# Expert-bias path: top-k weights summed before the transpose, block-diagonal b2 matmul, scratch re-aliasing and reordered second-layer combine

A Trainium2 kernel in raw Bass, reviewed for correctness before it was run.

## The reference

~~~python
import numpy as np
import jax
import jax.numpy as jnp
def _softmax(x, axis=-1):
    return jax.nn.softmax(x, axis=axis)
def _gelu(x):
    return jax.nn.gelu(x, approximate=True)
def _silu(x):
    return jax.nn.silu(x)
def _sigmoid(x):
    return jax.nn.sigmoid(x)
def _layernorm(x, axis=-1, eps=1e-05):
    m = jnp.mean(x, axis=axis, keepdims=True)
    v = jnp.var(x, axis=axis, keepdims=True)
    return (x - m) / jnp.sqrt(v + eps)
def _scatter_add(tgt, idx, src, axis=0):
    return tgt.at[idx].add(src)
def _segment_sum(src, seg, n):
    return jax.ops.segment_sum(src, seg, n)
kernel_name = 'mk_macaron_d1_jaxref_r8_ffa20f'
def setup_inputs(seed: int=0):
    np.random.seed(seed)
    _w = jnp.asarray
    def _L0_attn_setup():
        import jax, jax.numpy as jnp
        import numpy as np
        B, S, E, H = (2, 256, 128, 16)
        D = E // H
        key = jax.random.key(seed)
        ks = jax.random.split(key, 8)
        hidden_states = jax.random.normal(ks[0], (B, S, E), dtype=jnp.float32)
        Wq = jax.random.normal(ks[1], (E, E), dtype=jnp.float32) * 0.02
        Wk = jax.random.normal(ks[2], (E, E), dtype=jnp.float32) * 0.02
        Wv = jax.random.normal(ks[3], (E, E), dtype=jnp.float32) * 0.02
        bq = jnp.zeros((E,), jnp.float32)
        bk = jnp.zeros((E,), jnp.float32)
        bv = jnp.zeros((E,), jnp.float32)
        eye = jnp.eye(E, dtype=jnp.float32)
        Wfq = eye + jax.random.normal(ks[4], (E, E), dtype=jnp.float32) * 0.02
        Wfk = eye + jax.random.normal(ks[5], (E, E), dtype=jnp.float32) * 0.02
        bfq = jnp.zeros((E,), jnp.float32)
        bfk = jnp.zeros((E,), jnp.float32)
        return dict(hidden_states=hidden_states, Wq=Wq, bq=bq, Wk=Wk, bk=bk, Wv=Wv, bv=bv, Wfq=Wfq, bfq=bfq, Wfk=Wfk, bfk=bfk)
    _L0_attn_in = _L0_attn_setup()
    def _L0_ffn_setup():
        import jax, jax.numpy as jnp
        import numpy as np
        E = 32
        K = 4
        H = 128
        F = 128
        LIMIT = 7.0
        ALPHA = 1.702
        EPS = 1e-05
        def _rmsnorm(x, scale):
            t = x * jax.lax.rsqrt(jnp.mean(x * x, axis=-1, keepdims=True) + EPS)
            return t * scale
        def _swiglu(h):
            glu = jnp.minimum(h[..., ::2], LIMIT)
            lin = jnp.clip(h[..., 1::2], -LIMIT, LIMIT)
            return glu * jax.nn.sigmoid(ALPHA * glu) * (lin + 1.0)
        key = jax.random.key(seed)
        ks = jax.random.split(key, 8)
        B, S = (1, 128)
        x = jax.random.normal(ks[0], (B, S, H), dtype=jnp.float32)
        norm_scale = jnp.ones((H,), dtype=jnp.float32)
        gate_w = jax.random.normal(ks[1], (E, H), dtype=jnp.float32) * 0.02
        gate_b = jnp.zeros((E,), dtype=jnp.float32)
        w1 = jax.random.normal(ks[2], (E, 2 * F, H), dtype=jnp.float32) * 0.02
        b1 = jnp.zeros((E, 2 * F), dtype=jnp.float32)
        w2 = jax.random.normal(ks[3], (E, H, F), dtype=jnp.float32) * 0.02
        b2 = jnp.zeros((E, H), dtype=jnp.float32)
        return {'x': x, 'norm_scale': norm_scale, 'gate_w': gate_w, 'gate_b': gate_b, 'w1': w1, 'b1': b1, 'w2': w2, 'b2': b2}
    _L0_ffn_in = _L0_ffn_setup()
    _d = {'L0_attn_hidden_states': _L0_attn_in['hidden_states'], 'L0_attn_Wq': _L0_attn_in['Wq'], 'L0_attn_bq': _L0_attn_in['bq'], 'L0_attn_Wk': _L0_attn_in['Wk'], 'L0_attn_bk': _L0_attn_in['bk'], 'L0_attn_Wv': _L0_attn_in['Wv'], 'L0_attn_bv': _L0_attn_in['bv'], 'L0_attn_Wfq': _L0_attn_in['Wfq'], 'L0_attn_bfq': _L0_attn_in['bfq'], 'L0_attn_Wfk': _L0_attn_in['Wfk'], 'L0_attn_bfk': _L0_attn_in['bfk'], 'L0_ffn_norm_scale': _L0_ffn_in['norm_scale'], 'L0_ffn_gate_w': _L0_ffn_in['gate_w'], 'L0_ffn_gate_b': _L0_ffn_in['gate_b'], 'L0_ffn_w1': _L0_ffn_in['w1'], 'L0_ffn_b1': _L0_ffn_in['b1'], 'L0_ffn_w2': _L0_ffn_in['w2'], 'L0_ffn_b2': _L0_ffn_in['b2']}
    _x0 = _d['L0_attn_hidden_states']
    _d['L0_attn_hidden_states'] = jax.random.normal(jax.random.fold_in(jax.random.key(seed), 1), (16, 256, 128), dtype=_x0.dtype)
    del _x0
    return _d
def reference(L0_attn_hidden_states, L0_attn_Wq, L0_attn_bq, L0_attn_Wk, L0_attn_bk, L0_attn_Wv, L0_attn_bv, L0_attn_Wfq, L0_attn_bfq, L0_attn_Wfk, L0_attn_bfk, L0_ffn_norm_scale, L0_ffn_gate_w, L0_ffn_gate_b, L0_ffn_w1, L0_ffn_b1, L0_ffn_w2, L0_ffn_b2):
    def _L0_attn_ref(hidden_states, Wq, bq, Wk, bk, Wv, bv, Wfq, bfq, Wfk, bfk):
        import jax, jax.numpy as jnp
        import numpy as np
        B, S, E, H = (2, 256, 128, 16)
        D = E // H
        b, s, e = hidden_states.shape
        d = e // H
        q = jax.nn.softmax((hidden_states @ Wq.T + bq) @ Wfq.T + bfq, axis=-1)
        k = jax.nn.softmax((hidden_states @ Wk.T + bk) @ Wfk.T + bfk, axis=-1)
        v = hidden_states @ Wv.T + bv
        split = lambda t: t.reshape(b, s, H, d).transpose(0, 2, 1, 3)
        q, k, v = (split(q), split(k), split(v))
        scores = jnp.einsum('bhsd,bhtd->bhst', q, k)
        probs = scores / jnp.sum(scores, axis=-1, keepdims=True)
        ctx = jnp.einsum('bhst,bhtd->bhsd', probs, v)
        return ctx.transpose(0, 2, 1, 3).reshape(b, s, e)
    def _L0_ffn_ref(x, norm_scale, gate_w, gate_b, w1, b1, w2, b2):
        import jax, jax.numpy as jnp
        import numpy as np
        E = 32
        K = 4
        H = 128
        F = 128
        LIMIT = 7.0
        ALPHA = 1.702
        EPS = 1e-05
        def _rmsnorm(x, scale):
            t = x * jax.lax.rsqrt(jnp.mean(x * x, axis=-1, keepdims=True) + EPS)
            return t * scale
        def _swiglu(h):
            glu = jnp.minimum(h[..., ::2], LIMIT)
            lin = jnp.clip(h[..., 1::2], -LIMIT, LIMIT)
            return glu * jax.nn.sigmoid(ALPHA * glu) * (lin + 1.0)
        B, S, _ = x.shape
        t = _rmsnorm(x, norm_scale)
        g = t @ gate_w.T + gate_b
        tf = t.reshape(-1, H)
        gf = g.reshape(-1, E)
        T = tf.shape[0]
        vals, idx = jax.lax.top_k(gf, K)
        w = jax.nn.softmax(vals, axis=-1)
        combine = jnp.zeros((T, E), dtype=tf.dtype).at[jnp.arange(T)[:, None], idx].add(w)
        h1 = jnp.einsum('th,efh->tef', tf, w1) + b1
        h = _swiglu(h1)
        hw = h * combine[:, :, None]
        out = jnp.einsum('tef,ehf->th', hw, w2) + combine @ b2
        return x + out.reshape(B, S, H)
    x = L0_attn_hidden_states
    x = x + 0.5 * _L0_ffn_ref(_layernorm(x, axis=-1), L0_ffn_norm_scale, L0_ffn_gate_w, L0_ffn_gate_b, L0_ffn_w1, L0_ffn_b1, L0_ffn_w2, L0_ffn_b2)
    x = x + _L0_attn_ref(_layernorm(x, axis=-1), L0_attn_Wq, L0_attn_bq, L0_attn_Wk, L0_attn_bk, L0_attn_Wv, L0_attn_bv, L0_attn_Wfq, L0_attn_bfq, L0_attn_Wfk, L0_attn_bfk)
    x = x + 0.5 * _L0_ffn_ref(_layernorm(x, axis=-1), L0_ffn_norm_scale, L0_ffn_gate_w, L0_ffn_gate_b, L0_ffn_w1, L0_ffn_b1, L0_ffn_w2, L0_ffn_b2)
    return x
_drawn_inputs = setup_inputs
def setup_inputs(seed=0):
    import zlib
    import numpy as np
    out = dict(_drawn_inputs(seed))
    spreads = {'L0_attn_bq': (0.0, 0.1),
     'L0_attn_bk': (0.0, 0.1),
     'L0_attn_bv': (0.0, 0.1),
     'L0_attn_bfq': (0.0, 0.1),
     'L0_attn_bfk': (0.0, 0.1),
     'L0_ffn_norm_scale': (1.0, 0.2),
     'L0_ffn_gate_b': (0.0, 0.1),
     'L0_ffn_b1': (0.0, 0.1),
     'L0_ffn_b2': (0.0, 0.1)}
    factors = {}
    for name, (base, spread) in spreads.items():
        noise = np.random.default_rng([zlib.crc32(name.encode()), seed]).standard_normal(out[name].shape)
        drawn = base * np.exp(spread * noise) if base else spread * noise
        out[name] = jnp.asarray(drawn.astype(out[name].dtype))
    for name, factor in factors.items():
        out[name] = (out[name] * factor).astype(out[name].dtype)
    return out
~~~

## The kernel before

This version passed the check below.

Parts that the change does not touch are left out, as marked.

~~~python
from contextlib import ExitStack
import concourse.bass as bass
from concourse import mybir
P = 128
H = 128
NTOK = 4096
NTILE = NTOK // P
NCHUNK = 2
CT = NTILE // NCHUNK
NE = 32
TOPK = 4
PAIRS = CT * TOPK
GT = 4
EW = 3 * H
ST = -(-(CT * TOPK + NE - 1) // (2 * GT)) * 2 * GT
NG = ST // GT
GW = GT * H
SLOTS = ST * P
NB = CT // 2
NHEAD = 16
HD = H // NHEAD
EPS = 1e-5
LIMIT = 7.0
NPHASE = 2 * NCHUNK
NRG = CT // GT
CG = 4
NCG = CT // CG
KVW = H + NHEAD
NGF = NCHUNK * NG
SCALAR_TILES = [t for t in range(CT) if t % GT < GT // 2]
VECTOR_TILES = [t for t in range(CT) if t % GT >= GT // 2]
COMB_A = NG + 4
CTA = 10
COMB_B = 2
CTB = 4
DENSE = 1
ROUTED = (CT, CT, CT - DENSE, CT - DENSE)
SUMMED = [TOPK * sum(ROUTED[:ph]) for ph in range(NPHASE + 1)]
TD = CT - DENSE
TILES = [n * TOPK + NE - 1 for n in ROUTED[::NCHUNK]]
GROUPS = [-(-n // GT) for n in TILES]
STORE_LAG = 6
XBUF = 4
NIDLE = 18
NIDLE_E = (36, 34)
ALU = mybir.AluOpType
ACT = mybir.ActivationFunctionType
# ... lines 48 to 52 left out
X_AXIS = mybir.AxisListType.X
# ... lines 54 to 69 left out
def build(nc, x, wq, bq, wk, bk, wvT, bv, wfqT, bfq, wfkT, bfk,
          nscale, gwT, gate_b, w12T, b1, b2, out, xs, ys):
    with ExitStack() as ctx:
        def sb(name, shape, dt=F32):
            return ctx.enter_context(nc.sbuf_tensor(name, shape, dt))
        def sem(name):
            return ctx.enter_context(nc.semaphore(name))
        X = sb("X", [P, NTILE * H])
        U = sb("U", [P, CT * H])
        planes = sb("planes", [P, NTILE * 2 * H], U16)
        W = sb("W", [P, NE * EW])
        YG = sb("YG", [P, PAIRS, H])
        xP = sb("xP", [P, XBUF, 2 * GW], U16)
        xT = sb("xT", [P, 2, GW])
        lin = sb("lin", [P, 2, GW])
        swish = sb("swish", [P, 2, GW])
        hid = sb("hid", [P, 2, GW])
        hidT = sb("hidT", [P, 2, GW])
        yrow = sb("yrow", [P, 2, GW])
        cap = sb("cap", [P, 1])
        denseT = sb("denseT", [P, NCHUNK * P])
        dense_w = sb("dense_w", [P, NCHUNK, NE])
        ident = sb("ident", [P, P])
        centre = sb("centre", [P, P])
        overH = sb("overH", [3, P], BF16)
        before = sb("before", [P, P], BF16)
        ones = sb("ones", [P, P], BF16)
        parts_on = sb("parts_on", [96, P], BF16)
        expert_no = sb("expert_no", [P, NE], BF16)
        slot_no = sb("slot_no", [NE, ST])
        steps128 = sb("steps128", [NE, CT])
# ... lines 101 to 156 left out
        wtop = sb("wtop", [P, NCHUNK * PAIRS])
        arow = lin
        aT = hidT[:, 0].rearrange("p (s n) -> p s n", s=2)
        nmax = sb("nmax", [P, 2, 4])
        esm = swish[:].rearrange("p s (a h) -> p s a h", a=4)
        ssum = sb("ssum", [P, 2, 4])
        vext = sb("vext", [P, 2, 2, H + 2])
        qT = hidT[:, 1].rearrange("p (s n) -> p s n", s=2)
        kvd = sb("kvd", [P, 2, KVW])
        weightsT = [[swish[:].rearrange("p s n -> p (s n)"), hid[:].rearrange("p s n -> p (s n)")],
                    [xT[:].rearrange("p s n -> p (s n)"), hidT[:].rearrange("p s n -> p (s n)")]]
        drec = sb("drec", [P, 2, NHEAD])
        DW = NCHUNK * P
        dswish, dlin, dhid, dhidT = (a[:, :, 0:DW] for a in (swish, lin, hid, hidT))
        diag = xP[:, 0:2, :].bitcast(F32)[:, :, 0:DW]
        PS = ctx.enter_context(nc.psum_tensor("PS", [P, 8, 512], F32))
        TP = [PS[:, 0, :], PS[:, 1, :]]
        H1 = [PS[:, 2:4, :].rearrange("p a n -> p (a n)"), PS[:, 4:6, :].rearrange("p a n -> p (a n)")]
        HT = [PS[:, 0, :], PS[:, 6, :]]
        YP = [PS[:, 7, :], PS[:, 1, :]]
        LOG = [PS[:, 2, 0:GT * NE], PS[:, 5, 0:GT * NE]]
        RANK = PS[:, 3, :]
        CNT = PS[0:NE, 4, 0:1]
        SPAN = PS[0:NE, 4, 2:3]
        BASE = PS[:, 4, 4:4 + NE]
        EID = PS[0:1, 4, 64:64 + ST]
        EXPERT = PS[:, 7, 384:384 + NE]
        WTOP = [PS[:, 5, 256 + c * PAIRS:256 + (c + 1) * PAIRS] for c in range(NCHUNK)]
        DH1 = [PS[:, 4, :], PS[:, 5, :]]
        DHT = [PS[:, 7, 0:DW], PS[:, 2, 0:DW]]
        DY = PS[:, 0:2, 0:H]
        KV = PS[:, 6, 0:H + 2]
        CTX = PS[:, 7, 0:2 * KVW].rearrange("p (a n) -> p a n", a=2)
        x_loaded = [sem(f"x_loaded{g}") for g in range(NRG)]
        x_rest_loaded = sem("x_rest_loaded")
        router_loaded = sem("router_loaded")
        b_loaded = sem("b_loaded")
# ... lines 194 to 202 left out
        stats_done = [sem(f"stats_done{c}") for c in range(NCHUNK)]
        var_ready = sem("var_ready")
        std_ready = sem("std_ready")
        norm_ready = sem("norm_ready")
        u_done = sem("u_done")
        u2_done = sem("u2_done")
        res_ready = sem("res_ready")
        base_done = sem("base_done")
        weighted = sem("weighted")
        b2_turned = sem("b2_turned")
        b2_copied = sem("b2_copied")
        b2_done = sem("b2_done")
        b2_added = sem("b2_added")
        uT_done = sem("uT_done")
        tT_done = sem("tT_done")
        logits_done = sem("logits_done")
        top_done = sem("top_done")
        topi_done = sem("topi_done")
        dlog_ready = sem("dlog_ready")
# ... lines 222 to 230 left out
        route_done = sem("route_done")
        scattered = [sem(f"scattered{c}") for c in range(NCHUNK)]
        xrow_loaded = [sem(f"xrow_loaded{b}") for b in range(XBUF)]
        turned = sem("turned")
        xT_ready = sem("xT_ready")
        xT_half_ready = sem("xT_half_ready")
        h1_ready = sem("h1_ready")
        y_ready = sem("y_ready")
        denseT_ready = sem("denseT_ready")
        dense_w_ready = sem("dense_w_ready")
        dh1_ready = sem("dh1_ready")
        dswish_ready = sem("dswish_ready")
        dlin_ready = sem("dlin_ready")
        dhid_ready = sem("dhid_ready")
        diag_ready = sem("diag_ready")
        dturned = sem("dturned")
        dhidT_ready = sem("dhidT_ready")
        dy_done = sem("dy_done")
        dense_added = sem("dense_added")
# ... lines 250 to 287 left out
        ZN = 8 * H
        zero = YG[:, 0:8, :].rearrange("p (o a) h -> p o (a h)", o=1)
        ZW = PAIRS // 2 * H
        NZ = SLOTS * H // (P * ZW)
        assert NZ * P * ZW == SLOTS * H
        NROUTER, NB12, NATTN, NW = 3, 3 + TOPK, 7 + 3, 1
        NCONST = 20
# ... lines 295 to 312 left out
        def _(sp):
# ... lines 314 to 322 left out
            for k in range(TOPK):
                sp.dma_start(b2_s[NE * k:NE * k + NE, :], b2).then_inc(b_loaded, 16)
            sp.wait_ge(zero_ready, 1)
            for c in range(NCHUNK):
# ... lines 327 to 337 left out
                    sp.dma_start(qkvW[:, 2 * H:3 * H], wvT).then_inc(attn_loaded, 16)
                    sp.dma_start(bqk_s[:, 0:1], bq).then_inc(attn_loaded, 16)
                    sp.dma_start(bqk_s[:, 1:2], bk).then_inc(attn_loaded, 16)
                    for n, src in enumerate((bfq, bfk, bv)):
                        sp.dma_start(abias_f[:, n * H:(n + 1) * H], src.partition_broadcast(96)).then_inc(attn_loaded, 16)
                    sp.wait_ge(bias_ready, 2)
                    for q in range(3):
                        sp.dma_start(b1_3[q:q + 1, :].rearrange("o (e n) -> o e n", n=2 * H),
                                     b1_p[NE * q:NE * q + NE, :]).then_inc(b1_spread, 16)
            def experts(f):
                def load(c, k, b):
                    wait_count(sp, xT_ready, k + (f * NGF + c * NG - XBUF + 1))
                    wait_count(sp, xT_half_ready, k + (f * NGF + c * NG - XBUF + 1))
                    sp.dma_start_transpose(xP[:, b, :].rearrange("p (w n) -> p w n", w=2),
                                           xs_v[c][bass.ds(k, 1)].rearrange("g r n -> (g r) n"))\
                        .then_inc(xrow_loaded[b], 16)
                def store(c, k, r):
                    if isinstance(k, int) and k >= GROUPS[f]:
                        return
# ... lines 357 to 377 left out
            for c in range(NCHUNK):
                for g in range(NCG):
                    first, stop = g * CG, min((g + 1) * CG, TD)
                    if c and g == NCG - 1:
                        stop -= 1
                    sp.wait_ge(b2_added, NCHUNK + c + 1)
                    sp.wait_ge(combined, SUMMED[NCHUNK + c] + TOPK * stop)
                    t = c * CT + first
                    sp.dma_start(out_v[c * NCG + g][:, 0:stop - first],
                                 X[:, t * H:(t + stop - first) * H].rearrange("p (t h) -> p t h", h=H)).then_inc(out_stored, 16)
                    if c and g == NCG - 2:
                        sp.wait_ge(dense_added, 1)
                        for d in range(NCHUNK):
                            t = d * CT + TD
                            sp.dma_start(out_v[t // CG][:, t % CG], X[:, t * H:(t + 1) * H]).then_inc(out_stored, 16)
            sp.wait_ge(combined, SUMMED[NPHASE])
            t = CT + TD - 1
            sp.dma_start(out_v[t // CG][:, t % CG], X[:, t * H:(t + 1) * H]).then_inc(out_stored, 16)
            sp.wait_ge(out_stored, 16 * (NCHUNK * NCG + NCHUNK + 1))
        @block.gpsimd
        def _(pool):
# ... lines 399 to 469 left out
            def keep_to_front(i):
                if 20 <= i < 32 and (i - 20) % 3 == 0:
                    pool.wait_ge(mask_ready, NRG + (i - 20) // 3 + 1)
                elif i == 31:
                    pool.wait_ge(counted, NCHUNK)
                elif i == 33:
                    pool.wait_ge(based, 2 * NCHUNK)
                elif i == 35:
                    pool.wait_ge(fold_done, 1)
                elif 36 <= i < 36 + NE // 2:
                    pool.wait_ge(w_ready, i - 35)
                elif i == 54:
                    pool.wait_ge(b2_copied, 2)
                elif i == 58:
                    pool.wait_ge(b2_done, 1)
                elif i == 61:
                    pool.wait_ge(b2_added, 1)
            def keep_to_attention(c, i):
                ph = NCHUNK + c
                k, part = divmod((i - 9 - 2 * c) * 355 // 100, 10)
                if 0 <= k <= NB + 1 and part < 4:
                    pool.wait_ge(qkv_turned, c * (NB + 2) + k + 1)
                elif 2 <= k <= NB + 2:
                    pool.wait_ge(ctx_kv_done, c * (NB + 1) + k - 1)
                elif i == 47 or i == 49:
                    pool.wait_ge(logits_done, ph * NRG + (i - 45) // 2)
                elif 53 <= i < 53 + 2 * NRG and i % 2:
                    pool.wait_ge(mask_ready, ph * NRG + (i - 51) // 2)
                elif i == 61:
                    pool.wait_ge(counted, ph + 1)
            def keep_to_b2(i):
                if i == 16:
                    pool.wait_ge(b2_copied, 4 * NCHUNK)
                elif i == 20 or i == 24:
                    pool.wait_ge(b2_done, NCHUNK + (i - 16) // 4)
            def keep_to_dense(i):
                keep_to_b2(i)
                if i > 25 and i % 2:
                    pool.wait_ge(dhid_ready, (i - 21) // 2)
            def scatter(ph):
                c = ph % NCHUNK
                pool.wait_ge(rows_ready, CT * ph + (GT if ph else 1))
                if ph < NCHUNK:
                    pool.wait_ge(filled[c], 16 * NZ)
# ... lines 514 to 532 left out
            def gather(ph):
# ... lines 534 to 539 left out
                for t in range(ROUTED[ph]):
                    if ph and t % CG == 0:
                        pool.wait_ge(combined, SUMMED[ph - 1] + TOPK * min(t + CG, ROUTED[ph - 1]))
                    wait_count(pool, gathered[t % 2], 16 * TOPK * tiles_gathered(ph, t))
                    for k in range(TOPK):
# ... lines 545 to 551 left out
                        pool.indirect_dma_start(
                            out=YG[:, t * TOPK + k, :], out_offset=None,
                            in_=ys[c], in_offset=bass.IndirectOffsetOnAxis(ap=row[:, i:i + 1], axis=0),
                        ).then_inc(last_gathered if ph == NPHASE - 1 and (t, k) == (TD - 1, TOPK - 1)
                                   else gathered[t % 2], 16)
            for f in range(2):
# ... lines 558 to 562 left out
        def _(act):
# ... lines 564 to 567 left out
            def route(ph, n):
# ... lines 569 to 581 left out
                for q in range(NRG):
                    Q = ph * NRG + q
# ... lines 584 to 672 left out
            def attention(c, n):
# ... lines 674 to 682 left out
                def step(k, r, m):
# ... lines 684 to 686 left out
                    if live(k, 0, NB):
                        act.wait_ge(qkv_turned, k + (a0 + 1))
                        a.activation(aT[:, r, :], PS[:, 0, 0:2 * H], ACT.Copy).then_inc(aT_ready, 1)
                    if live(k, 2, NB):
                        act.wait_ge(qkv_turned, k + (a0 + 1))
                        wait_count(act, ctx_kv_done, k + (b0 - 2))
                        a.activation(qT[:, r, :], PS[:, 1, 0:2 * H], ACT.Copy).then_inc(qT_ready, 1)
                    if live(k, 1, NB):
                        act.wait_ge(nmax_ready, k + n0)
                        wait_count(act, ctx_kv_done, k + (b0 - 2))
                        for i in range(4):
                            a.activation(esm[:, s, i, :], PS[:, 2 + 2 * s + i // 2, (i % 2) * H:(i % 2 + 1) * H], ACT.Exp,
                                         bias=nmax[:, s, i:i + 1], accum_out=ssum[:, s, i:i + 1]).then_inc(esm_ready, 1)
                    if c == 0 and live(k, 1, NB):
                        act.wait_ge(srec_ready, k + n0)
# ... lines 702 to 706 left out
            for c in range(NCHUNK):
                route(c, c)
            def shifted_w1(k, r, m):
                act.wait_ge(shift_done, k + 1)
                a.activation(w1_pair(k), TP[r].rearrange("p (e n) -> p e n", e=2), ACT.Copy).then_inc(w_ready, 1)
            sweep(act, 0, NE // 2, 0, shifted_w1)
            def add_b2(f):
                for c in range(NCHUNK):
                    act.wait_ge(b2_turned, f * NCHUNK + c + 1)
                    for i in range(2):
                        a.activation(weightsT[c][i], PS[:, 2 * i:2 * i + 2, :].rearrange("p b n -> p (b n)"), ACT.Copy)\
                            .then_inc(b2_copied, 1)
            add_b2(0)
            act.wait_ge(b2_done, NCHUNK)
            experts(0)
            for c in range(NCHUNK):
                attention(c, NCHUNK + 2 * c)
                route(NCHUNK + c, NCHUNK + 2 * c + 1)
            experts(1)
            add_b2(1)
            def dense_step(e, r):
# ... lines 728 to 734 left out
                if live(e, 2, NE):
                    act.wait_ge(dturned, e - 1)
                    wait_count(act, dy_done, e - 3)
                    a.activation(dhidT[:, r, :], DHT[r], ACT.Copy).then_inc(dhidT_ready, 1)
                if live(e, 0, NE):
                    wait_count(act, dturned, e - 1)
                    for c in range(NCHUNK):
                        a.activation(diag[:, r, c * P:(c + 1) * P], ident[:], ACT.Copy,
                                     scale=dense_w[:, c, bass.ds(e, 1)]).then_inc(diag_ready, 1)
            act.wait_ge(dense_w_ready, NCHUNK)
            sweep(act, 4, NE, 3, dense_body(dense_step))
        @block.vector
        def _(dve):
            v = nc.vector
            linked = [0]
            def link(ins):
                linked[0] += 1
                ins.then_inc(chain, 1)
                dve.wait_ge(chain, linked[0])
# ... lines 754 to 771 left out
            def route(ph, n, between=None):
                c = ph % NCHUNK
                normalise(c, 1 if ph < NCHUNK else 3, n, slice(CT, 2 * CT))
                link(v.tensor_scalar(bscale[:], rs[:, 0:CT], 0.5, 1.0, ALU.mult, ALU.add))
                v.scalar_tensor_tensor(bshift[:], sum2[:], -0.25, rs[:, 0:CT], ALU.mult, ALU.mult).then_inc(res_ready, 1)
                dve.wait_ge(norm_ready, n + 1)
                wait_count(dve, uT_done, NRG * ph)
                wait_count(dve, planes_ready, NRG * ph)
                for t in VECTOR_TILES:
                    i = (c * CT + t) * H
                    v.tensor_scalar(U[:, t * H:(t + 1) * H], X[:, i:i + H], rs[:, CT + t:CT + t + 1], nshift[:, t:t + 1],
                                    ALU.mult, ALU.add).then_inc(u2_done, 1)
                if between:
                    between()
# ... lines 786 to 790 left out
                for q in range(NRG):
                    Q = ph * NRG + q
# ... lines 793 to 907 left out
            class Combine:
                def __init__(self, t, r, m, c, f):
                    self.t, self.r, self.m, self.c, self.f, self.ph = t, r, m, c, f, f * NCHUNK + c
                def add(self, j):
# ... lines 912 to 917 left out
                    v.scalar_tensor_tensor(xt, YG[:, bass.ds(t * TOPK + j, 1), :].rearrange("p o h -> p (o h)"),
                                           wtop[:, bass.ds(t * TOPK + (self.c * PAIRS + j), 1)], xt,
                                           ALU.mult, ALU.add).then_inc(combined, 1)
                def stats(self):
                    dve.wait_ge(combined, self.t * TOPK + (SUMMED[self.ph] + TOPK))
                    stats(self.t + self.c * CT, self.c)
            def experts(f):
# ... lines 925 to 957 left out
                if f == 0:
                    dve.wait_ge(cap_ready, 2)
                    dve.wait_ge(b2_added, NCHUNK)
                dve.wait_ge(base_done, CT * (f * NCHUNK + 1))
                join(0, 0, 0, 0)
# ... lines 963 to 971 left out
                        step(i * 4 + (COMB_A + j), j % 2, COMB_A + j, i, Combine(i * 2 + j // 2, j // 2, i, 0, f) if j % 2 else None)
                for k in range(COMB_A + 2 * CTA - 4, NGF + 1):
                    t = (k - COMB_A) // 2
                    step(k, k % 2, k, 0, Combine(t, t % 2, t // 2, 0, f) if k % 2 and t < CTA else None)
            def combine(ph, first, stop):
                c = ph % NCHUNK
                bank = 6 if c else 0
                if ph == 0:
                    dve.wait_ge(hidT_ready, NGF - 1)
                if ph != NCHUNK:
                    dve.wait_ge(b2_added, ph // NCHUNK * NCHUNK + NCHUNK)
                done = SUMMED[ph] + TOPK * first
                for t0 in range(first, stop, 2):
                    tiles = range(t0, min(t0 + 2, stop))
                    n = len(tiles)
                    ending = ph == NPHASE - 1 and t0 == TD - 1
                    for t in tiles:
                        dve.wait_ge(gathered[t % 2], 16 * (TOPK * (tiles_gathered(ph, t) + 1) - ending))
                    if t0 > first:
                        dve.wait_ge(combined, done - TOPK * 2)
                    for k in range(TOPK):
                        for t in tiles:
                            if k:
                                dve.wait_ge(combined, done + n * (k - 1) + t - t0 + 1)
                            if ending and k == TOPK - 1:
                                dve.wait_ge(last_gathered, 16)
# ... lines 998 to 1000 left out
                            v.scalar_tensor_tensor(part if k < TOPK - 1 else xt, YG[:, t * TOPK + k, :], wtop[:, w:w + 1],
                                                   part if k else xt, ALU.mult, ALU.add).then_inc(combined, 1)
                    done += n * TOPK
                    if ph < NCHUNK:
                        for t in tiles:
                            dve.wait_ge(combined, done - n + t - t0 + 1)
                            stats(c * CT + t, c)
            def attention(c, n):
                n0, a0, b0 = c * NB, c * (NB + 2), c * (NB + 1)
                normalise(c, 2, n, slice(0, CT))
                def step(k, r):
# ... lines 1012 to 1018 left out
                    if live(k, 1, NB):
                        dve.wait_ge(qkv_turned, k + (a0 + 1))
                        v.tensor_reduce(nmax[:, s, :].rearrange("p (a b) -> p a b", a=2),
                                        PS[:, 2 + 2 * s:4 + 2 * s, 0:2 * H].rearrange("p a (b h) -> p a b h", b=2),
                                        X_AXIS, ALU.max, negate=True).then_inc(nmax_ready, 1)
                    add(0)
                    if live(k, 3, NB):
# ... lines 1026 to 1029 left out
                        v.tensor_tensor(CTX[:, :, 0:H].rearrange("p a (h d) -> p a h d", d=HD),
                                        CTX[:, :, 0:H].rearrange("p a (h d) -> p a h d", d=HD),
                                        drec[:].rearrange("p a (h o) -> p a h o", o=1).broadcast_to([P, 2, NHEAD, HD]),
                                        ALU.mult).then_inc(ctxs_ready, 1)
                        add(2)
                        dve.wait_ge(ctxs_ready, k + (n0 - 2))
# ... lines 1036 to 1051 left out
                    if live(k, 2, NB):
                        dve.wait_ge(ctx_kv_done, k + (b0 - 1))
                        v.tensor_tensor(kvd[:, r, 0:H], KV[:, 0:H], headblock[:], ALU.mult).then_inc(kvd_ready, 1)
                        v.tensor_tensor(kvd[:, r, H:KVW], headcol[:], KV[:, H:H + 1].broadcast_to([P, NHEAD]),
                                        ALU.mult).then_inc(kvd_ready, 1)
                    add(3)
                    if live(k, 3, NB):
# ... lines 1059 to 1072 left out
            for c in range(NCHUNK):
# ... lines 1074 to 1083 left out
                if c == 0:
# ... lines 1085 to 1087 left out
                    link(v.tensor_tensor(centre[:], centre[:], ident[:], ALU.add))
                    v.tensor_scalar(centre[:], centre[:], scale_col[:, 0:1], None, ALU.mult).then_inc(centre_ready, 1)
            dve.wait_ge(fold_done, 1)
            dve.wait_ge(attn_loaded, 16 * NATTN)
            v.tensor_copy(qkvW[:, 0:2 * H], PS[:, 6, 0:2 * H]).then_inc(fold_copied, 1)
            v.tensor_tensor(abias_f[:, 0:2 * H], abias_f[:, 0:2 * H], PS[0:96, 7, 0:2 * H], ALU.add).then_inc(fold_copied, 1)
            dve.wait_ge(fold_copied, 2)
            split(abias_f, abias_r, abias_p)
            def weigh_b2(f):
                dve.wait_ge(base_done, CT * NCHUNK * (f + 1))
                for c in range(NCHUNK):
                    link(v.tensor_copy(WTOP[c], wtop[:, c * PAIRS:(c + 1) * PAIRS]))
                for c in range(NCHUNK):
                    if c:
                        dve.wait_ge(b2_turned, f * NCHUNK + c)
                        if f:
                            dve.wait_ge(dense_w_ready, c)
                    v.tensor_tensor(place[:].rearrange("p (t e) -> p t e", e=NE),
                                    chosen[:, c * PAIRS * NE:(c + 1) * PAIRS * NE].rearrange("p (t e) -> p t e", e=NE),
                                    WTOP[c].rearrange("p (t o) -> p t o", o=1).broadcast_to([P, PAIRS, NE]), ALU.mult)\
                        .then_inc(weighted, 1)
                    if f:
                        dve.wait_ge(weighted, NCHUNK + c + 1)
                        v.tensor_reduce(dense_w[:, c, :], place[:, TD * TOPK * NE:CT * TOPK * NE]
                                        .rearrange("p (k e) -> p e k", e=NE), X_AXIS, ALU.add).then_inc(dense_w_ready, 1)
            def add_b2(f):
                if f:
                    dve.wait_ge(combined, SUMMED[NCHUNK + 1])
                    dve.wait_ge(dense_w_ready, NCHUNK)
                for c in range(NCHUNK):
                    dve.wait_ge(b2_done, f * NCHUNK + c + 1)
                    xc = X[:, c * CT * H:(c + 1) * CT * H]
                    b = 0 if c else 4
                    v.tensor_tensor(xc, xc, PS[:, b:b + 4, :].rearrange("p b n -> p (b n)"), ALU.add).then_inc(b2_added, 1)
            def dense():
                ph = NPHASE - 1
                span = 3
                def step(e, r):
                    dve.wait_ge(dswish_ready, e + 1)
                    wait_count(dve, dhid_ready, e - 1)
                    v.tensor_scalar(dlin[:, r, :].rearrange("p (c f) -> p c f", f=H),
                                    DH1[r].rearrange("p (c g f) -> p g c f", g=2, f=H)[:, 1],
                                    1 - LIMIT, 1 + LIMIT, ALU.max, ALU.min).then_inc(dlin_ready, 1)
                    dve.wait_ge(dlin_ready, e + 1)
                    wait_count(dve, dturned, e - 1)
                    v.scalar_tensor_tensor(dhid[:, r, :], dswish[:, r, :], cap[:, 0:1], dlin[:, r, :], ALU.min, ALU.mult)\
                        .then_inc(dhid_ready, 1)
                dve.wait_ge(b2_added, NPHASE)
                for e in range(2 * span):
                    step(e, e % 2)
                    if e % span == span - 1:
                        for k in range(TOPK):
                            Combine(e // span, e // span, 0, NCHUNK - 1, 1).add(k)
                with dve.Fori(0, NE // (2 * span) - 1) as i:
                    for j in range(2 * span):
                        step(i * (2 * span) + (2 * span + j), j % 2)
                        tile = Combine(i * 2 + (2 + j // span), j // span, i + 1, NCHUNK - 1, 1)
                        if j % span == 0:
                            tile.add(0)
                        elif j % span == 1:
                            tile.add(1)
                            tile.add(2)
                        else:
                            tile.add(3)
                for e in range(NE // (2 * span) * 2 * span, NE):
                    step(e, e % 2)
                xd = X[:].rearrange("p (c n) -> p c n", c=NCHUNK)[:, :, TD * H:(TD + 1) * H]
                dve.wait_ge(dy_done, NE)
                v.tensor_tensor(xd, xd, DY, ALU.add).then_inc(dense_added, 1)
                combine(ph, NE // (2 * span) * 2, TD)
            weigh_b2(0)
            add_b2(0)
            experts(0)
            combine(0, CTA, CT)
            attention(0, NCHUNK)
            slots, slots_to_rows, weights = route(NCHUNK, NCHUNK + 1, lambda: combine(NCHUNK - 1, CTB, CTB + 6))
            slots(GT, CT)
            slots_to_rows(GT, CT)
            weights()
            combine(NCHUNK - 1, CTB + 6, CT)
            attention(1, NCHUNK + 2)
            slots, slots_to_rows, weights = route(NCHUNK + 1, NCHUNK + 3)
            slots(GT, CT)
            slots_to_rows(GT, CT)
            weights()
            experts(1)
            weigh_b2(1)
            combine(NCHUNK, CTA, TD)
            add_b2(1)
            dense()
        @block.tensor
        def _(pe):
            te = nc.tensor
            def turn(dst, src, n):
                for q in range(n):
                    last = te.transpose(dst[:, q * P:(q + 1) * P], src[:, q * H:(q + 1) * H], ident[:])
                return last
            def route(ph):
                c = ph % NCHUNK
                def turned(q):
                    pe.wait_ge(u_done, CT // 2 * ph + (q + 1) * (GT // 2))
                    pe.wait_ge(u2_done, CT // 2 * ph + (q + 1) * (GT // 2))
                    wait_count(pe, tT_done, ph * NRG + q - 1)
                    turn(TP[q % 2], U[:, q * GW:(q + 1) * GW], GT).then_inc(uT_done, 1)
                def scores(q):
                    pe.wait_ge(tT_done, ph * NRG + q + 1)
# ... lines 1194 to 1202 left out
                def rank(q):
# ... lines 1204 to 1208 left out
                    if q == NRG - 1:
                        for i in range(GT):
                            last = te.matmul(CNT, own[i], ones[:, 0:1], start=False, stop=(i == GT - 1))
                        last.then_inc(counted, 1)
                    te.matmul(RANK[:, first:stop], before[:], mask[:, first:stop], start=(q == 0), stop=False)
                    for i in range(GT - 1):
# ... lines 1215 to 1298 left out
            def attention(c):
                n0 = c * NB
                def step(k, r, m):
# ... lines 1302 to 1309 left out
                    if live(k, 0, NB):
# ... lines 1311 to 1313 left out
                        if not live(k, 2, NB):
                            last.then_inc(qkv_turned, 1)
                    if live(k, 2, NB):
                        pe.wait_ge(esm_ready, (k + (n0 - 1)) * 4)
                        wait_count(pe, qT_ready, k + (n0 - 2))
                        for i in range(2):
                            last = te.transpose(PS[:, 1, i * P:(i + 1) * P], esm[:, r, 2 * i, :], ident[:])
                        last.then_inc(qkv_turned, 1)
                    if live(k, 3, NB):
                        pe.wait_ge(kvd_ready, (k + (n0 - 2)) * 2)
# ... lines 1324 to 1328 left out
                        if not live(k, 2, NB):
                            last.then_inc(ctx_kv_done, 1)
                    if live(k, 2, NB):
                        pe.wait_ge(v_copied, (k + (n0 - 1)) * 2)
                        wait_count(pe, kvd_ready, (k + (n0 - 2)) * 2)
                        for i in range(2):
                            last = te.matmul(KV, esm[:, r, 2 * i + 1, :], vext[:, r, i, :], start=(i == 0), stop=(i == 1))
                        last.then_inc(ctx_kv_done, 1)
                sweep(pe, 4, NB, 3, step, steps=4)
            pe.wait_ge(const_step, NCONST)
# ... lines 1339 to 1343 left out
            pe.wait_ge(attn_loaded, 16 * NATTN)
            for n, (w, wf) in enumerate(((wq_s, wfq_s), (wk_s, wfk_s))):
                te.matmul(PS[:, 6, n * H:(n + 1) * H], w[:], wf[:], start=True, stop=True)
            for n, wf in enumerate((wfq_s, wfk_s)):
                last = te.matmul(PS[0:96, 7, n * H:(n + 1) * H], bqk_s[:, n:n + 1].broadcast_to([P, 96]), wf[:],
                                 start=True, stop=True)
            last.then_inc(fold_done, 1)
            def add_b2(f):
                for c in range(NCHUNK):
                    pe.wait_ge(weighted, f * NCHUNK + c + 1)
                    if c:
                        pe.wait_ge(b2_copied, 2 * (f * NCHUNK + c))
                    for b in range(NRG):
                        last = turn(PS[:, b, :], place[:, b * GW:(b + 1) * GW], GT)
                    last.then_inc(b2_turned, 1)
                for c in range(NCHUNK):
                    for i in range(2):
                        pe.wait_ge(b2_copied, 2 * (f * NCHUNK + c) + i + 1)
                        for t in range(CT // 2):
                            last = te.matmul(PS[:, (0 if c else 4) + 2 * i + t // GT, t % GT * H:(t % GT + 1) * H],
                                             weightsT[c][i][:, t * P:(t + 1) * P], b2_s[:], start=True, stop=True)
                    last.then_inc(b2_done, 1)
            pe.wait_ge(w_loaded, 16 * NW)
            pe.wait_ge(b1_spread, 16 * 3)
            pe.wait_ge(centre_ready, 1)
            def shift(k, r, m):
                wait_count(pe, w_ready, k - 1)
                o = TP[r].rearrange("p (e n) -> p e n", e=2)
                te.matmul(o, centre[:], w1_pair(k), start=True, stop=False)
                te.matmul(o, overH[:], b1_3[:, bass.ds(k * (4 * H), 4 * H)].rearrange("p (e n) -> p e n", e=2),
# ... lines 1374 to 1381 left out
            for f in range(2):
                pe.wait_ge(route_done, (f + 1) * NCHUNK)
                pe.wait_ge(rows_ready, CT * (f + 1) * NCHUNK)
                if f == 0:
                    pe.wait_ge(b2_added, NCHUNK)
                for i in range(NIDLE_E[f]):
                    te.matmul(YP[0], ones[:], ones[:, 0:1].broadcast_to([P, GW]), start=True, stop=True)
# ... lines 1389 to 1398 left out
            def dense_step(e, r):
                s = 1 - r
                if live(e, 0, NE):
                    wait_count(pe, dlin_ready, e - 1)
                    for c in range(NCHUNK):
                        last = te.matmul(DH1[r][:, c * 2 * H:(c + 1) * 2 * H], denseT[:, c * P:(c + 1) * P],
                                         W[:, bass.ds(e * EW, 2 * H)], start=True, stop=True)
                    last.then_inc(dh1_ready, 1)
                if live(e, 2, NE):
                    pe.wait_ge(dhid_ready, e - 1)
                    pe.wait_ge(diag_ready, NCHUNK * (e - 1))
                    wait_count(pe, dhidT_ready, e - 3)
                    for c in range(NCHUNK):
                        last = te.matmul(DHT[r][:, c * P:(c + 1) * P], dhid[:, r, c * H:(c + 1) * H],
                                         diag[:, r, c * P:(c + 1) * P], start=True, stop=True)
                    last.then_inc(dturned, 1)
                if live(e, 3, NE):
                    pe.wait_ge(dhidT_ready, e - 2)
                    for c in range(NCHUNK):
                        last = te.matmul(DY[:, c, :], dhidT[:, s, c * P:(c + 1) * P],
                                         W[:, bass.ds(e * EW + (2 * H - 3 * EW), H)],
                                         start=isinstance(e, int) and e == 3, stop=isinstance(e, int) and e == NE + 2)
                    last.then_inc(dy_done, 1)
            pe.wait_ge(denseT_ready, NCHUNK)
            pe.wait_ge(b2_added, NPHASE)
            sweep(pe, 4, NE, 3, dense_body(dense_step))
def kernel(L0_attn_hidden_states, L0_attn_Wq, L0_attn_bq, L0_attn_Wk, L0_attn_bk, L0_attn_Wv, L0_attn_bv,
# ... lines 1426 to 1448 left out
    for name, a in laid:
        a = np.ascontiguousarray(a)
        arrays["in_" + name] = a
        args.append(nc.dram_tensor("in_" + name, a.shape, mybir.dt.from_np(a.dtype), kind="ExternalInput").ap())
    out = nc.dram_tensor("out", (NTOK, H), F32, kind="ExternalOutput").ap()
    xs = [nc.dram_tensor(f"xs{c}", (SLOTS, H), F32, kind="Internal").ap() for c in range(NCHUNK)]
    ys = [nc.dram_tensor(f"ys{c}", (SLOTS, H), F32, kind="Internal").ap() for c in range(NCHUNK)]
# ... lines 1456 to 1459 left out
~~~

## The change

The change shrinks the `combine @ b2` step. VectorE sums the four top-k weights per expert into `wsum`, so each chunk needs four transposes instead of sixteen. One 512-column matmul per group of four token tiles against a block-diagonal `b2_d` then replaces four narrow ones. `wsum`, its transpose, `b2_d` and the block mask reuse idle scratch (`lin`, `swish`, `xP`, `nmax`), and the dense expert tile takes its weights straight from `wsum`. In the second layer each chunk's bias is added as soon as it is ready, and the last chunk-0 combines are spread over the first dense steps.

~~~diff
--- before.py
+++ after.py
@@ -87,9 +87,8 @@
         hidT = sb("hidT", [P, 2, GW])
         yrow = sb("yrow", [P, 2, GW])
         cap = sb("cap", [P, 1])
         denseT = sb("denseT", [P, NCHUNK * P])
-        dense_w = sb("dense_w", [P, NCHUNK, NE])
         ident = sb("ident", [P, P])
         centre = sb("centre", [P, P])
         overH = sb("overH", [3, P], BF16)
         before = sb("before", [P, P], BF16)
@@ -162,10 +161,13 @@
         ssum = sb("ssum", [P, 2, 4])
         vext = sb("vext", [P, 2, 2, H + 2])
         qT = hidT[:, 1].rearrange("p (s n) -> p s n", s=2)
         kvd = sb("kvd", [P, 2, KVW])
-        weightsT = [[swish[:].rearrange("p s n -> p (s n)"), hid[:].rearrange("p s n -> p (s n)")],
-                    [xT[:].rearrange("p s n -> p (s n)"), hidT[:].rearrange("p s n -> p (s n)")]]
+        wsum = lin
+        wsumT = swish
+        b2_d = xP[:, 2, :].bitcast(F32)
+        own_block = nmax[:, 0, :]
+        dense_w = wsum[:, :, TD * NE:CT * NE]
         drec = sb("drec", [P, 2, NHEAD])
         DW = NCHUNK * P
         dswish, dlin, dhid, dhidT = (a[:, :, 0:DW] for a in (swish, lin, hid, hidT))
         diag = xP[:, 0:2, :].bitcast(F32)[:, :, 0:DW]
@@ -180,9 +182,9 @@
         SPAN = PS[0:NE, 4, 2:3]
         BASE = PS[:, 4, 4:4 + NE]
         EID = PS[0:1, 4, 64:64 + ST]
         EXPERT = PS[:, 7, 384:384 + NE]
-        WTOP = [PS[:, 5, 256 + c * PAIRS:256 + (c + 1) * PAIRS] for c in range(NCHUNK)]
+        WTOP = [PS[:, 2, 256 + c * PAIRS:256 + (c + 1) * PAIRS] for c in range(NCHUNK)]
         DH1 = [PS[:, 4, :], PS[:, 5, :]]
         DHT = [PS[:, 7, 0:DW], PS[:, 2, 0:DW]]
         DY = PS[:, 0:2, 0:H]
         KV = PS[:, 6, 0:H + 2]
@@ -208,8 +210,9 @@
         u2_done = sem("u2_done")
         res_ready = sem("res_ready")
         base_done = sem("base_done")
         weighted = sem("weighted")
+        b2_spread = sem("b2_spread")
         b2_turned = sem("b2_turned")
         b2_copied = sem("b2_copied")
         b2_done = sem("b2_done")
         b2_added = sem("b2_added")
@@ -236,9 +239,8 @@
         xT_half_ready = sem("xT_half_ready")
         h1_ready = sem("h1_ready")
         y_ready = sem("y_ready")
         denseT_ready = sem("denseT_ready")
-        dense_w_ready = sem("dense_w_ready")
         dh1_ready = sem("dh1_ready")
         dswish_ready = sem("dswish_ready")
         dlin_ready = sem("dlin_ready")
         dhid_ready = sem("dhid_ready")
@@ -343,8 +345,9 @@
                     sp.wait_ge(bias_ready, 2)
                     for q in range(3):
                         sp.dma_start(b1_3[q:q + 1, :].rearrange("o (e n) -> o e n", n=2 * H),
                                      b1_p[NE * q:NE * q + NE, :]).then_inc(b1_spread, 16)
+            sp.wait_ge(b2_done, NCHUNK)
             def experts(f):
                 def load(c, k, b):
                     wait_count(sp, xT_ready, k + (f * NGF + c * NG - XBUF + 1))
                     wait_count(sp, xT_half_ready, k + (f * NGF + c * NG - XBUF + 1))
@@ -478,9 +481,9 @@
                     pool.wait_ge(fold_done, 1)
                 elif 36 <= i < 36 + NE // 2:
                     pool.wait_ge(w_ready, i - 35)
                 elif i == 54:
-                    pool.wait_ge(b2_copied, 2)
+                    pool.wait_ge(b2_copied, 1)
                 elif i == 58:
                     pool.wait_ge(b2_done, 1)
                 elif i == 61:
                     pool.wait_ge(b2_added, 1)
@@ -498,9 +501,9 @@
                 elif i == 61:
                     pool.wait_ge(counted, ph + 1)
             def keep_to_b2(i):
                 if i == 16:
-                    pool.wait_ge(b2_copied, 4 * NCHUNK)
+                    pool.wait_ge(b2_copied, 2 * NCHUNK)
                 elif i == 20 or i == 24:
                     pool.wait_ge(b2_done, NCHUNK + (i - 16) // 4)
             def keep_to_dense(i):
                 keep_to_b2(i)
@@ -712,11 +715,9 @@
             sweep(act, 0, NE // 2, 0, shifted_w1)
             def add_b2(f):
                 for c in range(NCHUNK):
                     act.wait_ge(b2_turned, f * NCHUNK + c + 1)
-                    for i in range(2):
-                        a.activation(weightsT[c][i], PS[:, 2 * i:2 * i + 2, :].rearrange("p b n -> p (b n)"), ACT.Copy)\
-                            .then_inc(b2_copied, 1)
+                    a.activation(wsumT[:, c, :], PS[:, c, :], ACT.Copy).then_inc(b2_copied, 1)
             add_b2(0)
             act.wait_ge(b2_done, NCHUNK)
             experts(0)
             for c in range(NCHUNK):
@@ -740,9 +741,9 @@
                     wait_count(act, dturned, e - 1)
                     for c in range(NCHUNK):
                         a.activation(diag[:, r, c * P:(c + 1) * P], ident[:], ACT.Copy,
                                      scale=dense_w[:, c, bass.ds(e, 1)]).then_inc(diag_ready, 1)
-            act.wait_ge(dense_w_ready, NCHUNK)
+            act.wait_ge(weighted, 2 * NCHUNK)
             sweep(act, 4, NE, 3, dense_body(dense_step))
         @block.vector
         def _(dve):
             v = nc.vector
@@ -977,10 +978,9 @@
                 c = ph % NCHUNK
                 bank = 6 if c else 0
                 if ph == 0:
                     dve.wait_ge(hidT_ready, NGF - 1)
-                if ph != NCHUNK:
-                    dve.wait_ge(b2_added, ph // NCHUNK * NCHUNK + NCHUNK)
+                dve.wait_ge(b2_added, NCHUNK + 1 if ph == NCHUNK else ph // NCHUNK * NCHUNK + NCHUNK)
                 done = SUMMED[ph] + TOPK * first
                 for t0 in range(first, stop, 2):
                     tiles = range(t0, min(t0 + 2, stop))
                     n = len(tiles)
@@ -1096,30 +1096,25 @@
             def weigh_b2(f):
                 dve.wait_ge(base_done, CT * NCHUNK * (f + 1))
                 for c in range(NCHUNK):
                     link(v.tensor_copy(WTOP[c], wtop[:, c * PAIRS:(c + 1) * PAIRS]))
+                link(v.tensor_reduce(own_block, headcol[:].rearrange("p (i n) -> p i n", i=GT), X_AXIS, ALU.add))
+                v.tensor_tensor(b2_d.rearrange("p (i h) -> p i h", h=H), b2_s[:].rearrange("p (o h) -> p o h", o=1)
+                                .broadcast_to([P, GT, H]), own_block.rearrange("p (i o) -> p i o", o=1).broadcast_to([P, GT, H]),
+                                ALU.mult).then_inc(b2_spread, 1)
                 for c in range(NCHUNK):
-                    if c:
-                        dve.wait_ge(b2_turned, f * NCHUNK + c)
-                        if f:
-                            dve.wait_ge(dense_w_ready, c)
-                    v.tensor_tensor(place[:].rearrange("p (t e) -> p t e", e=NE),
-                                    chosen[:, c * PAIRS * NE:(c + 1) * PAIRS * NE].rearrange("p (t e) -> p t e", e=NE),
-                                    WTOP[c].rearrange("p (t o) -> p t o", o=1).broadcast_to([P, PAIRS, NE]), ALU.mult)\
-                        .then_inc(weighted, 1)
-                    if f:
-                        dve.wait_ge(weighted, NCHUNK + c + 1)
-                        v.tensor_reduce(dense_w[:, c, :], place[:, TD * TOPK * NE:CT * TOPK * NE]
-                                        .rearrange("p (k e) -> p e k", e=NE), X_AXIS, ALU.add).then_inc(dense_w_ready, 1)
-            def add_b2(f):
-                if f:
-                    dve.wait_ge(combined, SUMMED[NCHUNK + 1])
-                    dve.wait_ge(dense_w_ready, NCHUNK)
-                for c in range(NCHUNK):
-                    dve.wait_ge(b2_done, f * NCHUNK + c + 1)
-                    xc = X[:, c * CT * H:(c + 1) * CT * H]
-                    b = 0 if c else 4
-                    v.tensor_tensor(xc, xc, PS[:, b:b + 4, :].rearrange("p b n -> p (b n)"), ALU.add).then_inc(b2_added, 1)
+                    link(v.tensor_tensor(place[:].rearrange("p (t e) -> p t e", e=NE),
+                                         chosen[:, c * PAIRS * NE:(c + 1) * PAIRS * NE].rearrange("p (t e) -> p t e", e=NE),
+                                         WTOP[c].rearrange("p (t o) -> p t o", o=1).broadcast_to([P, PAIRS, NE]), ALU.mult))
+                    pl = place[:].rearrange("p (t k n) -> p k t n", k=2, n=2 * NE)
+                    link(v.tensor_tensor(pl[:, 0], pl[:, 0], pl[:, 1], ALU.add))
+                    v.tensor_tensor(wsum[:, c, :].rearrange("p (t e) -> p t e", e=NE), pl[:, 0, :, 0:NE], pl[:, 0, :, NE:2 * NE],
+                                    ALU.add).then_inc(weighted, 1)
+            def add_b2(f, c):
+                dve.wait_ge(b2_done, f * NCHUNK + c + 1)
+                xc = X[:, c * CT * H:(c + 1) * CT * H]
+                b = 0 if c else 4
+                v.tensor_tensor(xc, xc, PS[:, b:b + 4, :].rearrange("p b n -> p (b n)"), ALU.add).then_inc(b2_added, 1)
             def dense():
                 ph = NPHASE - 1
                 span = 3
                 def step(e, r):
@@ -1134,8 +1129,10 @@
                         .then_inc(dhid_ready, 1)
                 dve.wait_ge(b2_added, NPHASE)
                 for e in range(2 * span):
                     step(e, e % 2)
+                    if CTA + 2 + e < TD:
+                        combine(NCHUNK, CTA + 2 + e, CTA + 3 + e)
                     if e % span == span - 1:
                         for k in range(TOPK):
                             Combine(e // span, e // span, 0, NCHUNK - 1, 1).add(k)
                 with dve.Fori(0, NE // (2 * span) - 1) as i:
@@ -1155,9 +1152,10 @@
                 dve.wait_ge(dy_done, NE)
                 v.tensor_tensor(xd, xd, DY, ALU.add).then_inc(dense_added, 1)
                 combine(ph, NE // (2 * span) * 2, TD)
             weigh_b2(0)
-            add_b2(0)
+            for c in range(NCHUNK):
+                add_b2(0, c)
             experts(0)
             combine(0, CTA, CT)
             attention(0, NCHUNK)
             slots, slots_to_rows, weights = route(NCHUNK, NCHUNK + 1, lambda: combine(NCHUNK - 1, CTB, CTB + 6))
@@ -1171,10 +1169,12 @@
             slots_to_rows(GT, CT)
             weights()
             experts(1)
             weigh_b2(1)
-            combine(NCHUNK, CTA, TD)
-            add_b2(1)
+            dve.wait_ge(combined, SUMMED[NCHUNK] + TOPK * CTA)
+            add_b2(1, 0)
+            combine(NCHUNK, CTA, CTA + 2)
+            add_b2(1, 1)
             dense()
         @block.tensor
         def _(pe):
             te = nc.tensor
@@ -1349,20 +1349,17 @@
                                  start=True, stop=True)
             last.then_inc(fold_done, 1)
             def add_b2(f):
                 for c in range(NCHUNK):
-                    pe.wait_ge(weighted, f * NCHUNK + c + 1)
-                    if c:
-                        pe.wait_ge(b2_copied, 2 * (f * NCHUNK + c))
-                    for b in range(NRG):
-                        last = turn(PS[:, b, :], place[:, b * GW:(b + 1) * GW], GT)
-                    last.then_inc(b2_turned, 1)
-                for c in range(NCHUNK):
-                    for i in range(2):
-                        pe.wait_ge(b2_copied, 2 * (f * NCHUNK + c) + i + 1)
-                        for t in range(CT // 2):
-                            last = te.matmul(PS[:, (0 if c else 4) + 2 * i + t // GT, t % GT * H:(t % GT + 1) * H],
-                                             weightsT[c][i][:, t * P:(t + 1) * P], b2_s[:], start=True, stop=True)
+                    n = f * NCHUNK + c + 1
+                    pe.wait_ge(weighted, n)
+                    turn(PS[:, c, :], wsum[:, c, :], GT).then_inc(b2_turned, 1)
+                    pe.wait_ge(b2_copied, n)
+                    if c == 0:
+                        pe.wait_ge(b2_spread, f + 1)
+                    for q in range(NRG):
+                        last = te.matmul(PS[:, (0 if c else 4) + q, :], wsumT[:, c, q * GW // GT:(q + 1) * GW // GT], b2_d,
+                                         start=True, stop=True)
                     last.then_inc(b2_done, 1)
             pe.wait_ge(w_loaded, 16 * NW)
             pe.wait_ge(b1_spread, 16 * 3)
             pe.wait_ge(centre_ready, 1)
~~~

## The check

The check is the build for the chip, then a run in the instruction-level simulator with its race detector on. The run must end, and the outputs must be finite and agree with the reference within bounds. The ways it can end:

A. it passes
B. a data race: two accesses to the same memory (SBUF, PSUM or DRAM) that nothing orders, a PSUM bank conflict among them
C. a semaphore race: a wait that different increments can meet, or an increment or clear that is not ordered with a wait and can change what the wait sees
D. deadlock or hang: instructions wait on each other for ever, whether the build finds the cycle, the simulator stops, or the run times out
E. NaN or inf turns up in an output or on the way
F. wrong values: finite, but they differ from the reference by more than the check allows
G. a read of memory that was never written or still holds another tile's data, or an access out of bounds
H. the build refuses the kernel: no space, an operand or instruction that the hardware rules do not allow, or a check of the builder such as low-precision accumulation
I. the chip stops the program with an error

## The review, before the run

**Algebra.** `place` is laid out (tile, k, expert). `"p (t k n) -> p k t n"` with k=2, n=64 gives t=16. Adding the halves, then columns 0:32 and 32:64, sums the four k's. After the transpose, partition 32i+e holds tile i, expert e of group q. `b2_d` keeps b2 only where p//32 == i, provided `headcol` is the 0/1 indicator of p//8 (its definition is not shown). Bank q then holds tiles 4q..4q+3 in the order X uses. Correct.

**PSUM.**
- c=0 turns into bank 0 and multiplies into banks 4–7. c=1 turns into bank 1 and multiplies into banks 0–3.
- `WTOP` moved from bank 5 to bank 2. This is needed because the c=0 matmuls now wait only for the first `weighted`, while VectorE still reads `WTOP` for c=1. Its last read precedes the second `weighted`, which precedes any write to bank 2.
- ACT's reads of banks 0 and 1 are closed by `pe.wait_ge(b2_copied, n)`.
- Chunk-0 combines now run beside DY, which lives in banks 0–1. The old ph==NCHUNK combine already overlapped b2 work on every bank without a wait, so its hidden `part` should not be in PSUM.

**Counts.**
- `b2_copied` rises by 2 per layer. The waits 1 and `2 * NCHUNK` = 4 are reachable.
- `weighted` reaches 4 before ACT reads `dense_w`.
- `combined` is 168 before `add_b2(1, 0)`, 176 after tiles 10–11, and 188 = SUMMED[3] after tiles 12–14 at e=0,1,2. Gather of ph 3 at t=12 needs 188, and nothing earlier on VectorE waits for that gather.
- Stores still wait on both `b2_added` and `combined`. No cycle found.

**SBUF reuse.**
- `b2_d` in `xP[:, 2]`: layer 0 is protected by the new `sp.wait_ge(b2_done, NCHUNK)`, whose producers need nothing SP issues later. Layer 1 follows the last expert groups.
- `diag` uses `xP[:, 0:2]`, which is disjoint.
- `dense_w` is lin columns 480:512 and `dlin` is 0:256, also disjoint.
- ACT writes `swish` only after `b2_turned`.
- VectorE now reads `b2_s` and `headcol`. Their loading waits are in hidden lines, probably covered by the b1 split and by the chain through PE's `const_step`.

**Least trusted: `place` between c=0 and c=1 in `weigh_b2`.** The first two operations of each trip go through `link`. The third reads `pl[:, 0, ...]`, which is `place`, and only does `.then_inc(weighted, 1)`. The next VectorE instruction is c=1's `link(v.tensor_tensor(place[:]...` and it overwrites all of `place`. `link` waits after its own instruction, so no wait stands between that read and this write.

The old loop had `dve.wait_ge(b2_turned, ...)` for PE and, in layer 1, `dve.wait_ge(dense_w_ready, c)`. The latter ordered exactly this kind of VectorE read before a VectorE overwrite of `place`. Both are gone.

The kernel guards the same hazard elsewhere. `wait_count(dve, dhid_ready, e - 1)` comes before `dlin` is rewritten. `dve.wait_ge(combined, done - TOPK * 2)` comes before what looks like reuse of a `part` buffer. Every ACT and VectorE result also carries its own increment. This suggests program order on VectorE does not count as completion for the detector. The Trainium skill's page "VectorE: DVE Perf Modes" likewise says the drain between VectorE operations does not stand in for a semaphore, though its measurement is of read-after-write.

On an in-order engine the values would probably survive. A detector that orders only through semaphores would report the pair in layer 0. `dve.wait_ge(weighted, f * NCHUNK + c)` at the head of the c=1 trip would close it. A weaker case of the same kind is `wsum` overwriting `lin` after the last `hid` operations of `experts(1)`.

**Numerics.** fp32 throughout, with only the summation order changed.

Chances: A 0.36, B 0.52, C 0.01, D 0.03, E 0.01, F 0.03, G 0.02, H 0.02, I 0.00.

Forecast: B

## The result

The version failed with a data race.

~~~text
RaceCondition: Single-core race (core 0)
WRITE(place) without proper synchronization with prior op READ(place) which is DVE instruction #247, but this WRITE is only synchronized with DVE instructions through #246.
Prior Instruction I-4436 : DVE TensorTensor wait:S[chain]>=92 out=[dt.float32@lin_set:[[1024, 128], [1, 512]]] in=[dt.float32@place_set:[[2048, 128], [128, 16], [1, 32]], dt.float32@place_set+32:[[2048, 128], [128, 16], [1, 32]]] op=AluOpType.add  update:S[weighted]++1
Current Instruction I-4437 : DVE TensorTensor out=[dt.float32@place_set:[[2048, 128], [1, 2048]]] in=[dt.bfloat16@chosen_set+2048:[[4096, 128], [1, 2048]], dt.float32@PS_set+1344:[[4096, 128], [1, 64], [0, 32]]] op=AluOpType.mult  update:S[chain]++1
~~~

## The repair

A later version passed the same check. Against the failing version:

~~~diff
--- before.py
+++ after.py
@@ -1096,18 +1096,20 @@
             def weigh_b2(f):
                 dve.wait_ge(base_done, CT * NCHUNK * (f + 1))
                 for c in range(NCHUNK):
                     link(v.tensor_copy(WTOP[c], wtop[:, c * PAIRS:(c + 1) * PAIRS]))
                 link(v.tensor_reduce(own_block, headcol[:].rearrange("p (i n) -> p i n", i=GT), X_AXIS, ALU.add))
                 v.tensor_tensor(b2_d.rearrange("p (i h) -> p i h", h=H), b2_s[:].rearrange("p (o h) -> p o h", o=1)
                                 .broadcast_to([P, GT, H]), own_block.rearrange("p (i o) -> p i o", o=1).broadcast_to([P, GT, H]),
                                 ALU.mult).then_inc(b2_spread, 1)
                 for c in range(NCHUNK):
+                    if c:
+                        dve.wait_ge(weighted, f * NCHUNK + c)
                     link(v.tensor_tensor(place[:].rearrange("p (t e) -> p t e", e=NE),
                                          chosen[:, c * PAIRS * NE:(c + 1) * PAIRS * NE].rearrange("p (t e) -> p t e", e=NE),
                                          WTOP[c].rearrange("p (t o) -> p t o", o=1).broadcast_to([P, PAIRS, NE]), ALU.mult))
                     pl = place[:].rearrange("p (t k n) -> p k t n", k=2, n=2 * NE)
                     link(v.tensor_tensor(pl[:, 0], pl[:, 0], pl[:, 1], ALU.add))
                     v.tensor_tensor(wsum[:, c, :].rearrange("p (t e) -> p t e", e=NE), pl[:, 0, :, 0:NE], pl[:, 0, :, NE:2 * NE],
                                     ALU.add).then_inc(weighted, 1)
             def add_b2(f, c):
                 dve.wait_ge(b2_done, f * NCHUNK + c + 1)
~~~

## Why

**The fault.** In `weigh_b2` each trip of the chunk loop now runs three VectorE instructions over `place`. The first multiplies `chosen` by `WTOP[c]` into all of `place`. The second adds the two halves in place. The third reads `pl[:, 0, :, 0:NE]` and `pl[:, 0, :, NE:2 * NE]` and writes `wsum[:, c, :]`.

The first two go through `link`, which does `ins.then_inc(chain, 1)` and then `dve.wait_ge(chain, linked[0])`. The third only does `.then_inc(weighted, 1)`, with no wait behind it. The next VectorE instruction is the multiply of the following trip, which overwrites the whole of `place`. `link` waits after its own instruction, so it cannot protect that multiply from what came before it.

**How the message fits.**
- I-4436 writes `lin_set` from its start with 512 columns. `wsum = lin`, so this is `wsum[:, 0, :]`, the third instruction of the c=0 trip. Its inputs are `place_set` and `place_set+32`, 16 rows of 32 with step 128, and it updates `weighted`.
- I-4437 writes 2048 columns of `place_set`. It reads `chosen_set+2048`, and `PAIRS * NE` is 64 × 32 = 2048, so c=1. It also reads `PS_set+1344`. Bank 2 starts at 1024, and 1024 + 256 + 64 is `WTOP[1]`.
- I-4436 carries `wait:S[chain]>=92`, the wait left by the linked in-place add before it. I-4437 carries no wait. VectorE therefore knows that the add has completed, which fits "only synchronized with DVE instructions through #246". The read of `place` is #247, one later, so nothing orders the write after it.

The pair is a read followed by a write on one engine. Program order on VectorE did not satisfy the detector.

**How the change opened it.** Before the change, PE read `place` in the transposes, and `dve.wait_ge(b2_turned, f * NCHUNK + c)` held the c=1 multiply behind them. In the second layer a VectorE `tensor_reduce` also read `place`, and `dve.wait_ge(dense_w_ready, c)` covered it. The change moved PE's transposes to `wsum` and made `dense_w` a slice of `wsum` in place of that `tensor_reduce`, so both old waits lost their purpose and were removed. It also made a VectorE instruction the last reader of `place`, and that reader received no wait in their place.

**The repair.** It adds only `if c:` and `dve.wait_ge(weighted, f * NCHUNK + c)` at the head of the trip. For f=0, c=1 the wait is for 1; for f=1, c=1 it is for 3. In the printed code only the third instruction of a trip increments `weighted`. Layer 0 contributes 2, so the values 1 and 3 are reached exactly when the c=0 reader of that layer completes.

This is a real ordering on the reader's own completion, so it cures the fault rather than hiding it. It cannot deadlock, because the increment belongs to an instruction already issued ahead of the wait on the same queue.

The repair adds no wait at c=0, and it passed. In the printed lines, the previous reader for layer 1 is layer 0's c=1 trip. PE waits on its `weighted`, then raises `b2_done`, and `add_b2(0, 1)` on VectorE waits for that before anything of layer 1.

The repair holds no other lines. The re-aliasing of `lin`, `swish`, `xP` and `nmax`, the moved `WTOP` and the reordered combines all stayed as they were and passed.

**Not settled.** The message does not name the layer. Both layers issue the same operands, and the missing wait is in both. `weigh_b2(0)` comes first on VectorE, so layer 0 is the likelier source. Whether the values would have come out right was not run.

## On a chip

Nothing shown settles whether a chip would be harmed. The Trainium skill's page "VectorE: DVE Perf Modes" warns that the drain between VectorE instructions is no data fence, but it measures stale data only for a read after a write. This pair is a write after a read, which that page does not measure.

## The review in hindsight

The review named the cause, the letter and the line of the repair. The step that decided it was to ask, for each instruction of the new trip, which wait follows it: "`link` waits after its own instruction, so no wait stands between that read and this write." It then matched the deleted `dense_w_ready` wait to the same kind of hazard. It also took the code's own habits, such as `wait_count(dve, dhid_ready, e - 1)` before `dlin` is rewritten, as evidence that VectorE program order would not satisfy the detector.

It noted that the skill's measurement is of a read after a write; this pair is a write after a read.

One side remark did not hold. The "weaker case of the same kind", `wsum` overwriting `lin` after `experts(1)`, was offered without a line to support it. The repaired version left that order untouched and passed.

## What to carry to other kernels

When a buffer's last reader moves from one engine to another, removing the old engine's wait is only half of the work: find the new last reader and give the next overwrite a wait on that reader's completion. Do this even when reader and writer sit on the same VectorE queue, because the detector reported such a pair here. With a helper that increments and then waits, check every instruction that bypasses it, above all the last one of a loop trip against the first one of the next.
